# A change to a kernel

A Trainium2 kernel in raw Bass. Each change is traced through the code before it is run; then its result is given, and at the end why.

## The inputs

The reference program's inputs, by name, type and shape:

~~~text
x: float32 [8, 256, 512]
ctx_2048: float32 [8, 256, 512]
L0_attn_Wq: float32 [512, 2048]
L0_attn_Wk: float32 [512, 512]
L0_attn_Wv: float32 [512, 512]
L0_attn_Wo: float32 [2048, 512]
L0_attn_bo: float32 [512]
L0_xattn_ssm_kernel: float32 [32, 512]
L0_xattn_D: float32 [32]
L0_ffn_w_gate_up: float32 [4096, 512]
L0_ffn_w_proj: float32 [512, 2048]
~~~

## The kernel

This version passes the check below. Parts that the changes do not touch are left out, as marked.

~~~python
import itertools
from contextlib import ExitStack
import concourse.bass as bass
import numpy as np
from concourse import mybir
F32 = mybir.dt.float32
# ... lines 7 to 12 stand in the diff
AX_XY = mybir.AxisListType.XY
ABSMAX = bass.bass_isa.ReduceOp.absmax
P = 128
B, S, D = 8, 256, 512
TT = S // P
DB = D // P
NH, NG, DH = 32, 8, 64
REP = NH // NG
KV = NG * DH
HALF = DH // 2
K_UNITS = KV // (2 * P)
UNITS = K_UNITS + NG
LATE = 3
EARLY = UNITS - LATE
KEY_UNITS = {0: 0, 5: 1}
QUERY_UNITS = {n: g for g, n in enumerate(n for n in range(UNITS) if n not in KEY_UNITS)}
UNIT_OF_KEYS = {j: n for n, j in KEY_UNITS.items()}
UNIT_OF_QUERIES = {g: n for n, g in QUERY_UNITS.items()}
CB = NH * DH // P
CAUSAL = S + P
HM, HD = 32, 8
ND = HD // 2
NP = HD * ND + HD // 2
WRAP = HD + ND - 1
LB = D // P
HID = 4 * D
HB = HID // P
GROUP = 64
AHEAD = 4
SHARES = B - 1
WQT = 7
GUT, FIRST_GUT = 5, 2
# ... lines 45 to 65 left out
def decoder_layer(nc, x, ctx_pairs, wq, wk, wv, wo, bo, kern, dcoef, w_gu, w_p, rope_cos, rope_sin, key_bias, query_bias,
                  ident, out):
    x2_d = nc.dram_tensor("x2_scratch", (B * S, D), F32).ap()
    halves_d = nc.dram_tensor("unit_halves", (UNITS, 4, HALF, REP, S), F16).ap()
    kpad_d = nc.dram_tensor("kernel_padded", (HM, P + D), F32).ap()
    guq_d = nc.dram_tensor("gate_up_ternary", (2 * HID, D), BF16).ap()
    pq_d = nc.dram_tensor("proj_ternary", (D, HID), BF16).ap()
# ... lines 73 to 81 left out
    with ExitStack() as stack:
        def sem(name):
            return stack.enter_context(nc.semaphore(name))
# ... lines 85 to 90 left out
        ln_mv = sb("ln_mv", [P, TT, 2])
# ... lines 92 to 97 left out
        with ExitStack() as p1:
            sb1 = sb_in(p1)
            w_hi = sb1("w_hi", [P, DB, NH * DH + 2 * KV], F16)
            w_lo = sb1("w_lo", [P, DB, NH * DH + 2 * KV], F16)
            hT_halves = sb1("hT_halves", [P, 2 * DB, S], F16)
            xin = sb1("xin", [P, TT, D])
            parts = sb1("parts", [P, RING, 2, 2, S])
            ctx_hi = sb1("ctx_hi", [P, CB, S], F16)
            ctx_lo = sb1("ctx_lo", [P, CB, S], F16)
            xres = sb1("xres", [P, TT, D])
            ctx32 = sb1("ctx32", [P, 2, 2, S])
            q_both = sb1("q_both", [P, NH, S], F16)
            q_high = sb1("q_high", [P, NH, S], F16)
            k_high = sb1("k_high", [P, NG, S], F16)
            k_low = sb1("k_low", [P, NG, S], F16)
            halves = sb1("halves", [P, 2, 2, 2, S], F16)
            cos_s = sb1("cos_s", [P, S])
            sin_s = sb1("sin_s", [P, S])
            region_o = sb1("region_o", [P, CB * D])
# ... lines 117 to 119 left out
            bo_s = sb1("bo_s", [P, D])
            rinv = sb1("rinv", [P, S // SQ])
            wmax = sb1("wmax", [P, SCALES])
            wmax_piece = sb1("wmax_piece", [P, O_PIECES // 2])
            wmax_row = sb1("wmax_row", [P, O_PIECES])
            wtop = sb1("wtop", [P, SCALES])
            wpow = sb1("wpow", [P, SCALES])
            winv = sb1("winv", [P, SCALES])
            wscale = sb1("wscale", [P, SCALES])
            cap_scale = sb1("cap_scale", [P, Q_PIECES])
            dist_scale = sb1("dist_scale", [P, Q_PIECES])
            undo_o = sb1("undo_o", [P, 1])
            dcol = sb1("dcol", [HM, 1])
            gthr = sb1("gthr", [P, WQT, 512 // GROUP])
            gscale = sb1("gscale", [P, WQT, 512 // GROUP], BF16)
            key_sum = sb1("key_sum", [P, 2, REP, P])
            w_bf = sb1("w_bf", [P, WQT, 512], BF16)
            wffn = sb1("wffn", [P, WQT, 512])
        with ExitStack() as p2:
            sb2 = sb_in(p2)
            x2r = sb2("x2r", [P, B * TT, D])
            hbuf = sb2("hbuf", [P, 2 * TT, D])
            ln2_var = sb2("ln2_var", [P, B * TT])
            ln2_rstd = sb2("ln2_rstd", [P, B * TT])
            kv = sb2("kv", [P, 2, LB * B, NP])
            cpair = sb2("cpair", [P, AHEAD, LB * B, WRAP])
            toep = sb2("toep", [P, AHEAD, D])
            outT = sb2("outT", [P, LB, B, HM, HD])
            with ExitStack() as p2a:
                sb2a = sb_in(p2a)
                qT = sb2a("qT", [P, LB, B, HM, WRAP])
# ... lines 151 to 158 stand in the diff
                silu = sb3("silu", [P, 2, 2 * S])
                odd_halves = sb3("odd_halves", [P, 2 * DB, S], F16)
                token_halves = sb3("token_halves", [P, TT, 2, D], F16)
                sqsum = sb3("sqsum", [P, 2, 2 * S])
                sumT = sb3("sumT", [P, S])
                mean = sb3("mean", [P, S // SQ])
                rms = sb3("rms", [P, S // SQ])
                rmsT = sb3("rmsT", [P, S])
                ones = sb3("ones", [P, P])
                square = toep[:, 0:2, :]
                pairs = cpair[:].rearrange("p a c n -> p (a c n)").bitcast(F16)
                even_hi, even_lo = [pairs[:, v * DB * S:(v + 1) * DB * S].rearrange("p (k s) -> p k s", k=DB) for v in range(2)]
                even_halves = pairs[:, 0:2 * DB * S].rearrange("p (k s) -> p k s", k=2 * DB)
                h3_halves = (even_halves, odd_halves)
                h3_hi, h3_lo = (even_hi, odd_halves[:, 0:DB]), (even_lo, odd_halves[:, DB:])
                tail_hi, tail_lo = [guT[:, k, :].bitcast(F16).rearrange("p (c s) -> p c s", c=HB) for k in range(2)]
                hn_lo = kv[:].rearrange("p a c n -> p (a c n)").bitcast(F16)[:, 0:HB * S].rearrange("p (c s) -> p c s", c=HB)
        hT_hi, hT_lo = hT_halves[:, 0:DB], hT_halves[:, DB:]
        row_halves = parts[:, RING - 1].rearrange("p a h s -> p (a h s)").bitcast(F16).rearrange("p (i v d) -> p i v d", i=TT, v=2)
        wq_raw = region_o[:].rearrange("p (k n) -> p k n", k=DB)
        wo_parts = region_o[:].bitcast(F16).rearrange("p (c v r n) -> p c v r n", v=2, c=O_PIECES, n=D)
        wo_hi = [wo_parts[:, c, 0] for c in range(O_PIECES)]
        wo_lo = [wo_parts[:, c, 1] for c in range(O_PIECES)]
        wo_slots = region_o[:].rearrange("p (c r n) -> p c r n", c=O_PIECES, n=D)
        wo_raw = ([wo_slots[:, c + O_SHIFT] for c in range(O_PIECES - O_SHIFT)]
                  + [wffn[:, 2 * c + 2:2 * c + 4, :] for c in range(O_SHIFT)])
        wk_raw = region_c[:, 0:DB * KV].rearrange("p (k n) -> p k n", k=DB)
        wv_raw = region_c[:, DB * KV:2 * DB * KV].rearrange("p (k n) -> p k n", k=DB)
        scores_end = 3 * REP * CAUSAL
        sc = region_c[:, 0:scores_end].rearrange("p (n c) -> p n c", n=3)
        rsumT = region_c[:, scores_end + S:]
# ... lines 190 to 193 left out
        key_bias_s = xres[:, 0, 0:S // 2].bitcast(F16)
        kpad = ctx_lo[0:HM, CB // 2:].rearrange("p c s -> p (c s)").bitcast(F32)[:, 0:P + D]
# ... lines 196 to 271 left out
        sums_filled = sem("sums_filled")
        rsum_turned = sem("rsum_turned")
        rsum_inverted = sem("rsum_inverted")
        rsum_done = sem("rsum_done")
        ctx_hi_done = sem("ctx_hi_done")
        ctx_lo_done = sem("ctx_lo_done")
        pv_free = sem("pv_free")
        wo_filled = sem("wo_filled")
        wo_undone = sem("wo_undone")
        x2_ready = sem("x2_ready")
        x2_mv_done = sem("x2_mv_done")
        x2_stored = sem("x2_stored")
        w_rounded = sem("w_rounded")
        quant_step = sem("quant_step")
        spread_done = sem("spread_done")
        quant_stored = sem("quant_stored")
        x2r_in = [sem(f"x2r_in{n}") for n in range(2)]
        tern_in = sem("tern_in")
        qT_free = sem("qT_free")
        qT_last_free = sem("qT_last_free")
        h2_done = sem("h2_done")
        t2_filled = sem("t2_filled")
        qT_done = sem("qT_done")
        toep_in = [sem(f"toep_in{p}") for p in range(AHEAD)]
        kv_ready = sem("kv_ready")
        y_filled = sem("y_filled")
        y_first_filled = sem("y_first_filled")
        y_free = sem("y_free")
        halved = sem("halved")
        mix_done = sem("mix_done")
        ones_done = sem("ones_done")
        first_staged = sem("first_staged")
# ... lines 304 to 309 stand in the diff
        h3_hi_done = sem("h3_hi_done")
        h3_lo_done = sem("h3_lo_done")
        h3_in = sem("h3_in")
        up_filled = sem("up_filled")
        silu_done = sem("silu_done")
        hid_done = sem("hid_done")
        square_done = sem("square_done")
        sqsum_done = sem("sqsum_done")
        sqsum_joined = sem("sqsum_joined")
        sum_filled = sem("sum_filled")
        sum_turned = sem("sum_turned")
        rms_turned = sem("rms_turned")
        mean_done = sem("mean_done")
        rms_done = sem("rms_done")
        hn_done = sem("hn_done")
        hn_hi_done = sem("hn_hi_done")
        hn_lo_done = sem("hn_lo_done")
        down_filled = sem("down_filled")
        y_done = sem("y_done")
        out_stored = sem("out_stored")
        N_ROPE = 2
        FIRST_QUANT_STORES, QUANT_STORES = 16 * (1 + FIRST_PT), 16 * (1 + WQT - GUT)
        FIRST_LOADS, LOADS = 16 * (1 + FIRST_PT // PT_OF_BLOCK), 16 * 2
        STEPS = NG + 2
# ... lines 334 to 339 stand in the diff
        PLACED_K, PLACED_Q = 16 * 3, 16 * 2
        QUANT_STEPS = 11
        THRESHOLDS, DIGITS = 4, 8
        TURN = 512
        GU_TURNS = 2 * HID // TURN
        TURNS = GU_TURNS + HID // TURN
        SC_BANKS, PV_BANKS, SUM_BANK, WO_BANKS = (0, 1, 2), (3, 6), 7, (4, 5)
        def unit_bank(n):
            return SC_BANKS[(n + 2) % 3] if n < EARLY else WO_BANKS[(n - EARLY) % 2]
        FIRST_BANKS = (2, 0, 1, 5, 6, 3, 4, 5, 4, 5)
        AHEAD_BANKS = (4, 5, 4)
        def pv_bank(g):
            return PV_BANKS[g % 2]
        STORES = UNITS // 2
        X2_BANKS, X2_EARLY = SC_BANKS, (B - 1) * TT
        X2_LOADS = (range(0, 6), range(6, X2_EARLY))
        X2_BEHIND_OUTPUT = {3: range(0, 3), 5: range(8, 11), 6: range(11, X2_EARLY)}
        X2_BEHIND_VALUES = {6: range(3, 5), 7: range(5, 8)}
        X2_BEHIND_NORMALISE = {4: range(0, 4), 5: range(4, 7), 6: range(7, 9), 7: range(9, X2_EARLY)}
        def x2_bank(n):
            return X2_BANKS[n % 3] if n < X2_EARLY else (PV_BANKS[1], SUM_BANK)[n - X2_EARLY]
        def turned_x2(n):
            heads = slice(n % TT * (HM // TT), (n % TT + 1) * (HM // TT))
            return (bank[:, x2_bank(n), :].rearrange("p (l h r) -> p l h r", l=LB, r=HD), qT[:, :, n // TT, heads, :])
        LAST_X2 = B * TT - 1
        passed = sem("passed")
        def wait_apart(eng, signal, value):
            eng.wait_ge(signal, value)
            eng.sem_inc(passed, 1)
        block = stack.enter_context(nc.Block())
        @block.sync
        def _(sp):
# ... lines 372 to 417 left out
            sp.dma_start(kpad[:, P:P + D], kern).then_inc(kern_in, 16)
# ... lines 419 to 470 left out
            def load_head(h, p):
                src = bass.AP(kpad_d.tensor, h * (P + D) + 1, [[1, P], [1, D]])
# ... lines 473 to 502 left out
                late_units(b)
                store_ffn(b - 1)
                next_share(b)
                next_inputs(b)
            store_x2(B - 3)
            late_units(B - 2)
            store_ffn(B - 3)
            next_share(B - 2)
            next_residual(B - 2, 4 * TT * (B - 2) + 2 * TT)
            turn_rows(B - 1)
            place_early(B - 1)
            store_x2(B - 2)
            place_units(B - 1, range(EARLY, EARLY + 1))
            next_residual(B - 1, 4 * TT * (B - 1) + 2 * TT)
            for n in range(EARLY + 1, UNITS):
                place_units(B - 1, range(n, n + 1))
            def load_x2(n):
                tiles = slice(X2_LOADS[n].start, X2_LOADS[n].stop)
                rows = x2_d[tiles.start * P:tiles.stop * P]
                sp.dma_start(x2r[:, tiles, :], rows.rearrange("(n p) d -> p n d", p=P)).then_inc(x2r_in[n], 16)
            sp.wait_ge(unit_filled, UNITS * B)
            for n in range(2):
                load_x2(n)
            for h in range(AHEAD):
                load_head(h, h)
            store_ffn(SHARES - 1)
            with sp.Fori(0, HM // AHEAD - 1) as n:
                for p in range(AHEAD):
                    sp.wait_ge(y_filled, AHEAD * n + p + 1)
                    load_head(AHEAD * n + p + AHEAD, p)
            def turn_halves(b, p):
                for i in range(TT):
# ... lines 535 to 551 stand in the diff
            for i in range(TT):
                sp.wait_ge(y_done, TT * (B - 1) + i + 1)
                sp.dma_start(out_t[B - 1, :, i, :], x2r[:, TT * (B - 1) + i, :]).then_inc(out_stored, 16)
            sp.wait_ge(out_stored, 16 * (B - 1 + TT))
        @block.tensor
        def _(pe):
            def split_product(dst, pairs, first, last):
                n = len(pairs)
                for k, ((lh, ll), (rh, rl)) in enumerate(pairs):
                    pe.matmul(dst, lh, rh, start=first and k == 0, stop=False)
                    pe.matmul(dst, lh, rl, start=False, stop=False)
                    mm = pe.matmul(dst, ll, rh, start=False, stop=last and k == n - 1)
                return mm
            def turn(b, i, to=0):
                pe.wait_ge(ln_done, TT * b + i + 1)
                for k in range(DB):
                    mm = pe.transpose(bank[:, to + i, k * P:(k + 1) * P], xin[:, i, k * P:(k + 1) * P], ident_s[:])
                mm.then_inc(t_filled, 1)
            def feature_tile(dst, col):
                return split_product(dst, [((w_hi[:, k, col:col + P], w_lo[:, k, col:col + P]), (hT_hi[:, k, :], hT_lo[:, k, :]))
                                           for k in range(DB)], True, True)
            def project(b, n, first=False, to=None, between=None):
                if n == 0 and not first and to is None:
                    pe.wait_ge(hT_in, 16 * TT * (b - 1))
                elif n == 0:
                    pe.wait_ge(hT_lo_done, TT * (b + 1))
                elif to is not None and n == 2:
                    pe.wait_ge(unit_turned, UNITS * b + 1)
                elif first and n in (6, 7):
                    pe.wait_ge(v_ready, n - 5)
                elif first and n >= 8:
                    pe.wait_ge(unit_turned, n - 1)
# ... lines 584 to 684 left out
            def turn_x2(n):
# ... lines 686 to 688 left out
                for k in range(LB):
# ... lines 690 to 787 left out
            def convolve(h, n):
                pe.wait_ge(kv_ready, h + 1)
                convolve_some(n, slice(0, B), range(LB)).then_inc(y_filled, 1)
# ... lines 791 to 805 left out
            with pe.Fori(1, HM // AHEAD - 1) as q:
# ... lines 807 to 809 left out
            for n in range(AHEAD - 1):
                pe.wait_ge(y_free, HM - AHEAD + n - 1)
                convolve(HM - AHEAD + n, n)
            def turn_out_tile(i, to):
                for k in range(LB):
                    mm = pe.transpose(bank[:, to + i, k * P:(k + 1) * P], stage[:, k, i * P:(i + 1) * P], ident_s[:])
                mm.then_inc(to_filled, 1)
# ... lines 817 to 852 left out
                            pe.matmul(dst, guT[:, k, col:col + P], h3_hi[p][:, k, :], start=(k == 0), stop=False)
                            mm = pe.matmul(dst, guT[:, k, col:col + P], h3_lo[p][:, k, :], start=False, stop=(k == DB - 1))
                mm.then_inc(up_filled, 1)
            def sum_squares(b, p, tail=False):
                pe.wait_ge(sqsum_joined, b + 1)
                if not tail:
                    pe.wait_ge(y_done, TT * b)
                pe.matmul(bank[:, 0 if tail else 4, 0:S], ones[:], sqsum[:, p, 0:S], start=True, stop=True).then_inc(sum_filled, 1)
            def down(b, last=False, tail=False):
                hi, lo, to = (tail_hi, tail_lo, 6) if tail else (hn_hi, hn_lo, 4)
                for c in range(HB):
                    if c == TAIL_SUM_AT and last:
                        sum_squares(b + 1, 1, tail=True)
                    if c % 4 == 0:
                        pe.wait_ge(hn_lo_done, 4 * b + c // 4 + 1)
                    for i in range(TT) if not tail or c < TAIL_BOTH else ():
                        pe.matmul(bank[:, to + i, :], hi[:, c, i * P:(i + 1) * P], pT[:, c, :], start=(c == 0), stop=False)
                        mm = pe.matmul(bank[:, to + i, :], lo[:, c, i * P:(i + 1) * P], pT[:, c, :], start=False,
                                       stop=(c == HB - 1))
                        if c == HB - 1:
                            mm.then_inc(down_filled, 1)
                for i in range(TT) if tail else ():
                    for c in range(TAIL_BOTH, HB):
                        pe.matmul(bank[:, to + i, :], hi[:, c, i * P:(i + 1) * P], pT[:, c, :], start=False, stop=False)
                        mm = pe.matmul(bank[:, to + i, :], lo[:, c, i * P:(i + 1) * P], pT[:, c, :], start=False,
                                       stop=(c == HB - 1))
                    mm.then_inc(down_filled, 1)
            def ffn(b, p, first=False, last=False, turned=True):
                for n in range(HB // 2):
                    if first and n == 0:
                        first_up()
                    else:
# ... lines 885 to 891 stand in the diff
                if not first:
                    down(b - 1, last)
            pe.wait_ge(y_free, HM - 2)
            pe.wait_ge(kv_ready, HM)
            convolve_some(AHEAD - 1, slice(0, 1), range(LB)).then_inc(y_first_filled, 1)
            pe.wait_ge(y_free, HM - 1)
            pe.wait_ge(first_staged, 1)
            turn_out_tile(0, FIRST_OUT)
            pe.wait_ge(first_mixed, 2)
            convolve_some(AHEAD - 1, slice(1, B), (3,))
            pe.wait_ge(staged, 1)
            turn_out_tile(1, FIRST_OUT)
            convolve_some(AHEAD - 1, slice(1, B), (2, 1))
            turn_h3_tile(0, 0, FIRST_TURN3)
            convolve_some(AHEAD - 1, slice(1, B), (0,)).then_inc(y_filled, 1)
            turn_h3_tile(0, 1, FIRST_TURN3)
            pe.wait_ge(tern_in, 16 * TURNS)
            ffn(0, 0, first=True, turned=False)
            pe.wait_ge(ones_done, 1)
            ffn(1, 1, turned=False)
            with pe.Fori(1, B // 2 - 1) as i:
                ffn(2 * i, 0)
                ffn(2 * i + 1, 1)
            ffn(B - 2, 0)
            ffn(B - 1, 1, last=True)
            down(B - 1, tail=True)
        @block.scalar
        def _(act):
            def high(b, i, at=0):
                act.wait_ge(t_filled, TT * b + i + 1)
                act.activation(hT_hi[:, :, i * P:(i + 1) * P], bank[:, at + i, :].rearrange("p (k s) -> p k s", k=DB),
# ... lines 923 to 930 left out
            def sum_wo_rows(c):
                act.wait_ge(wo_in[c], 16)
                n = WO_BY_ROWS.index(c)
# ... lines 934 to 951 left out
            def high_unit(b, n, first=False):
# ... lines 953 to 955 left out
                act.copy(halves[:, n % 2, 0], parts[:, n % RING, 0]).then_inc(unit_hi_done, 1)
            def round_share(f):
                act.wait_ge(wffn_in, LOADS * f + FIRST_LOADS)
                act.copy(w_bf[:], wffn[:]).then_inc(w_rounded, 1)
            def spread(f, what, dst, step, tiles):
                act.wait_ge(quant_step, QUANT_STEPS * f + step)
                act.copy(dst[:, tiles].rearrange("p t (n c) -> p t n c", c=GROUP),
# ... lines 963 to 997 left out
            def take_x2(n):
                act.wait_ge(t2_filled, n + 1)
                src, dst = turned_x2(n)
                act.copy(dst[:, :, :, 0:HD], src)
                act.copy(dst[:, :, :, HD:WRAP], src[:, :, :, 0:WRAP - HD]).then_inc(qT_free, 1)
# ... lines 1003 to 1075 left out
                    if step == NG + 1:
                        for c in range(O_SHIFT):
                            high_wo(c)
                high_ctx(0, NG - 1, True)
                high_wo(O_SHIFT)
                for n in range(len(AHEAD_BANKS), EARLY):
                    for c in range(2 * n - 3, 2 * n - 1):
                        if c < O_PIECES:
                            high_wo(c)
                    if n == EARLY - 2:
                        for tiles in HALVES:
                            spread(0, gthr, w_cut, THRESHOLDS, tiles)
                    if n == EARLY - 1:
                        act.wait_ge(wo_lo_done, O_PIECES)
                        for tiles in HALVES:
                            spread(0, gscale, w_by, THRESHOLDS, tiles)
                    high_unit(1, n)
            first_batch()
            with act.Fori(1, B - 1) as b:
                attend(b)
            last_batch()
            act.wait_ge(quant_stored, QUANT_STORES * (SHARES - 1) + FIRST_QUANT_STORES)
            for n in range(TURNS):
                act.wait_ge(y_filled, n * (HM // TURNS) + 2)
                if n:
                    act.wait_ge(tern_in, 16 * n)
                if n < GU_TURNS:
                    rows = slice(n * TURN, (n + 1) * TURN)
                    act.dma_start_transpose(guT[:, :, rows], guq_d[rows]).then_inc(tern_in, 16)
                else:
                    cols = slice((n - GU_TURNS) * TURN, (n - GU_TURNS + 1) * TURN)
                    act.dma_start_transpose(pT[:, cols.start // P:cols.stop // P, :], pq_d[:, cols]).then_inc(tern_in, 16)
# ... lines 1108 to 1113 stand in the diff
                    act.activation(h3_hi[p][:, :, i * P:(i + 1) * P], bank[:, at + i, :].rearrange("p (k s) -> p k s", k=DB),
                                   ACT.Copy, scale=ACT_SCALE).then_inc(h3_hi_done, 1)
            def square_of(b, p, n, first):
                act.wait_ge(hid_done, HB // 2 * b + n + 1)
                if n >= 2 or not first:
                    act.wait_ge(sqsum_done, HB // 2 * b + n - 1)
                act.activation(square[:, n % 2], hid[:, p, 2 * n:2 * n + 2, :].rearrange("p a s -> p (a s)"),
                               ACT.Square).then_inc(square_done, 1)
            def high_hidden(b, p, q, hi=hn_hi):
                act.wait_ge(hn_done, 4 * b + q + 1)
# ... lines 1124 to 1131 stand in the diff
                    if first and n == FIRST_OUT_AT - 1:
                        act.wait_ge(mix_done, HM + 1)
                        stage_out(b + 1)
                    if n:
# ... lines 1136 to 1141 stand in the diff
                if not first and not last:
                    for i in range(TT):
                        act.wait_ge(h3_done, TT * (b + 1) + i + 1)
                        act.activation(token_halves[:, i, 0], hbuf[:, i, :], ACT.Copy, scale=ACT_SCALE).then_inc(h3_hi_done, 1)
            def stage_first(i):
                heads = slice(i * (HM // TT), (i + 1) * (HM // TT))
                act.copy(stage.rearrange("p l (h r) -> p l h r", r=HD)[:, :, heads, :],
                         outT[:, :, 0, heads, :]).then_inc((first_staged, staged)[i], 1)
            act.wait_ge(mix_done, HM // TT + 1)
            stage_first(0)
            act.wait_ge(first_mixed, 3)
            stage_first(1)
            high3(0, 0, FIRST_TURN3)
            act.activation(first_silu[:], ident_s[:, 0:1], ACT.Silu)
            act.wait_ge(y_free, HM)
            ffn(0, 0, first=True)
            ffn(1, 1)
            with act.Fori(1, B // 2 - 1) as i:
                ffn(2 * i, 0)
                ffn(2 * i + 1, 1)
            ffn(B - 2, 0)
            ffn(B - 1, 1, last=True)
            for q in range(4):
                high_hidden(B - 1, 1, q, tail_hi)
        @block.vector
        def _(dve):
            def statistics(src, i, n, mv):
                dve.bn_stats(ln_stats[:, i, :], src).then_inc(ln_step, 1)
                wait_apart(dve, ln_step, 2 * n + 1)
                dve.bn_aggr(mv, ln_stats[:, i, :]).then_inc(ln_step, 1)
            def standardise(dst, src, i, n, done):
                dve.wait_ge(rstd_done, n + 1)
                dve.tensor_scalar(dst, src, ln_mv[:, i, 0:1], ln_rstd[:, i:i + 1], ALU.subtract, ALU.mult).then_inc(done, 1)
            def prepare(b, at):
                dve.wait_ge(xin_in, 16 * (b + 1))
                for i in range(TT):
                    statistics(xin[:, i, :], i, at + i, ln_mv[:, i, :])
# ... lines 1179 to 1215 left out
            def output(b, i, dst=None):
# ... lines 1217 to 1219 left out
                scratch = ctx32[:].rearrange("p a h s -> p (a h s)")[:, i * D:(i + 1) * D]
                dve.scalar_tensor_tensor(scratch, bank[:, WO_BANKS[i], :], undo_o[:], bo_s[:], ALU.mult, ALU.add
                                         ).then_inc(wo_undone, 1)
                dve.wait_ge(wo_undone, TT * b + i + 1)
                dve.tensor_tensor(xres[:, i, :] if dst is None else dst, xres[:, i, :], scratch, ALU.add).then_inc(x2_ready, 1)
# ... lines 1225 to 1270 left out
            def largest_of_wo(c):
                n = WO_BY_MAX.index(c)
# ... lines 1273 to 1283 left out
            def statistics_of_x2(i, at):
                statistics(xres[:, i, :], i, at + i, x2_mv[:, i, :])
            def find_thresholds(f):
                base = QUANT_STEPS * f
                dve.wait_ge(w_rounded, f + 1)
                dve.tensor_reduce(gthr[:], w_bf[:].rearrange("p t (n c) -> p t n c", c=GROUP), AX_X, ALU.add,
# ... lines 1290 to 1300 left out
            def find_below(f):
                base = QUANT_STEPS * f + THRESHOLDS
                dve.wait_ge(quant_step, base + 1)
                dve.tensor_tensor(w_cut, w_bf[:], w_cut, ALU.add).then_inc(quant_step, 1)
# ... lines 1305 to 1308 left out
            def scale_digits(f, part):
# ... lines 1310 to 1316 left out
                else:
                    dve.tensor_tensor(w_ternary, w_bf[:], w_by, ALU.add).then_inc(quant_step, 1)
# ... lines 1319 to 1358 left out
            def standardise_x2(n):
# ... lines 1360 to 1368 left out
                dve.tensor_scalar(hbuf[:, n % (2 * TT), :], x2r[:, n, :], ln2_mv[:, n, 0:1], ln2_rstd[:, n:n + 1],
                                  ALU.subtract, ALU.mult).then_inc(h2_done, 1)
            def last_batch():
# ... lines 1372 to 1390 left out
                for i in range(TT):
                    output(b, i, x2r[:, X2_EARLY + i, :])
                for i in range(TT):
                    dve.wait_ge(x2_ready, TT * b + i + 1)
                    n = X2_EARLY + i
                    statistics(x2r[:, n, :], i, (2 * B - 1) * TT + i, ln2_mv[:, n, :])
                for n in range(X2_EARLY, B * TT):
                    standardise_x2(n)
            def first_batch():
# ... lines 1400 to 1432 left out
                dve.tensor_tensor(kpad[:, P:P + 1], kpad[:, P:P + 1], dcol[:], ALU.add).then_inc(kpad_step, 1)
# ... lines 1434 to 1495 left out
            def mix(h, p, first=False):
                dve.wait_ge(y_filled, h + 1)
                mix_behind(h, p, slice(0, LB * B))
                if not first:
                    dve.wait_ge(mix_done, h)
                mix_ahead(h, p, slice(0, LB * B)).then_inc(y_free, 1)
            def views(h, p, b):
                y = bank[:, 4 * p:4 * p + 4, :].rearrange("p l (b x) -> p (l b) x", b=B)
                q = qT[:, :, :, bass.ds(h, 1), :].rearrange("p l b a r -> p (l b) (a r)")
                return y[:, b], q[:, b], prod[:, p, b]
            def windows(v, offset, by):
                return bass.AP(v.tensor, v.offset + offset, [*v.ap[0:-1], *by])
            def mix_behind(h, p, b):
                y, q, slots = views(h, p, b)
                behind = ND * HD
                same = windows(q, 0, [[0, ND - 1], [1, HD]])
                dve.tensor_tensor(windows(slots, behind + 1, [[HD + 1, ND - 1], [1, HD]]), windows(y, HD, [[HD, ND - 1], [1, HD]]),
                                  same, ALU.mult)
                opposite = windows(y, ND * HD, [[1, ND]])
                dve.tensor_tensor(windows(slots, behind, [[HD + 1, ND]]), opposite, windows(q, ND, [[1, ND]]), ALU.mult)
                dve.tensor_tensor(windows(slots, HD * HD - ND, [[1, ND]]), opposite, windows(q, 0, [[1, ND]]), ALU.mult)
            def mix_ahead(h, p, b):
                y, q, slots = views(h, p, b)
                ahead = [[HD, ND], [1, HD]]
                return dve.tensor_tensor(windows(slots, 0, ahead), windows(y, 0, ahead), windows(q, 0, [[1, ND], [1, HD]]), ALU.mult)
            def gather(h, p, b=slice(0, LB * B), terms=ND):
                if terms == ND:
                    dve.wait_ge(halved, h + 1)
                slots = views(h, p, b)[2]
                out = outT[:, :, :, bass.ds(h, 1), :].rearrange("p l b a r -> p (l b) (a r)")[:, b]
                return dve.tensor_reduce(out, windows(slots, 0, [[1, HD], [HD, terms]]), AX_X, ALU.add)
            mix(0, 0, first=True)
            mix(1, 1, first=True)
            gather(0, 0).then_inc(mix_done, 1)
            with dve.Fori(1, HM // 2 - 1) as hp:
                for p in range(2):
                    mix(2 * hp + p, p)
                    gather(2 * hp + p - 1, 1 - p).then_inc(mix_done, 1)
            mix(HM - 2, 0)
            def residual_tile(b, i, at=OUT):
                tok = x2r[:, bass.ds(TT * b + i, 1), :].rearrange("p a d -> p (a d)")
                dve.wait_ge(to_filled, TT * b + i + 1)
                dve.tensor_tensor(tok, bank[:, at + i, :], tok, ALU.add).then_inc(x3_done, 1)
                wait_apart(dve, x3_done, TT * b + i + 1)
                statistics(tok, i, 2 * B * TT + TT * b + i, ln_mv[:, i, :])
# ... lines 1541 to 1546 stand in the diff
                    standardise(hbuf[:, i, :], tok, i, B + 3 + b, h3_done)
            def low3(b, p, at=OUT):
                for i in range(TT):
                    dve.wait_ge(h3_hi_done, TT * b + i + 1)
                    dve.scalar_tensor_tensor(h3_lo[p][:, :, i * P:(i + 1) * P], bank[:, at + i, :].rearrange("p (k s) -> p k s", k=DB),
                                             ACT_SCALE, h3_hi[p][:, :, i * P:(i + 1) * P], ALU.mult, ALU.subtract
                                             ).then_inc(h3_lo_done, 1)
            def gated(b, p, n):
                dve.wait_ge(silu_done, HB // 2 * b + n + 1)
                dve.scalar_tensor_tensor(hid[:, p, 2 * n:2 * n + 2, :].rearrange("p a s -> p (a s)"), bank[:, 2 + n % 2, :],
                                         1.0 / ACT_SCALE, silu[:, n % 2], ALU.mult, ALU.mult).then_inc(hid_done, 1)
            def mean_square(b, at=4):
                dve.wait_ge(sum_filled, b + 1)
                dve.transpose(sumT[:], bank[:, at, 0:S]).then_inc(sum_turned, 1)
                wait_apart(dve, sum_turned, b + 1)
                dve.tensor_scalar(mean[:], sumT[:].rearrange("p (n c) -> p n c", c=SQ)[:, :, 0], 1.0 / (HID * ACT_SCALE ** 2),
                                  RMS_EPS / ACT_SCALE ** 2, ALU.mult, ALU.add).then_inc(mean_done, 1)
            def spread_rms(b):
                wait_apart(dve, rms_done, b + 1)
                dve.transpose(rmsT[:], rms[:].unsqueeze(2).to_broadcast([P, S // SQ, SQ])).then_inc(rms_turned, 1)
            def scaled(b, p, q):
                if q == 0:
                    dve.wait_ge(rms_turned, b + 1)
                    dve.wait_ge(square_done, HB // 2 * (b + 1))
                h = hid[:, p, 4 * q:4 * q + 4, :]
                dve.tensor_tensor(h, h, rmsT[:].unsqueeze(1).to_broadcast([P, 4, S]), ALU.mult).then_inc(hn_done, 1)
            def low_hidden(b, p, q, hi=hn_hi, lo=hn_lo):
                dve.wait_ge(hn_hi_done, 4 * b + q + 1)
                rows = slice(4 * q, 4 * q + 4)
                dve.tensor_tensor(lo[:, rows, :], hid[:, p, rows, :], hi[:, rows, :], ALU.subtract).then_inc(hn_lo_done, 1)
            def finish(b, at=4):
                for i in range(TT):
                    tok = x2r[:, bass.ds(TT * b + i, 1), :].rearrange("p a d -> p (a d)")
                    dve.wait_ge(down_filled, TT * b + i + 1)
                    dve.scalar_tensor_tensor(tok, bank[:, at + i, :], 1.0 / ACT_SCALE, tok, ALU.mult, ALU.add).then_inc(y_done, 1)
            def ffn(b, p, first=False, last=False):
                for n in range(HB // 2):
                    if first and n == FIRST_OUT_AT + 1:
                        residual(b + 1)
                    if first and n == FIRST_OUT_AT + 2:
                        residual_standardised(b + 1)
                    if first and n == FIRST_TURN3_AT + 1:
                        low3(b + 1, 1 - p)
                    if n == 2 and not first:
                        spread_rms(b - 1)
                    if not first and 2 <= n < 6:
                        scaled(b - 1, 1 - p, n - 2)
                    gated(b, p, n)
                    if first and n == 0:
                        gather(HM - 2, 0, others)
                        gather(HM - 1, 1, others).then_inc(mix_done, 2)
                        dve.wait_ge(mix_done, HM + 1)
                        dve.memset(ones[:], 1.0).then_inc(ones_done, 1)
                    if not first and 2 <= n < 6:
                        low_hidden(b - 1, 1 - p, n - 2)
# ... lines 1602 to 1608 stand in the diff
                        dve.wait_ge(h3_hi_done, TT * (b + 1) + i + 1)
                        dve.scalar_tensor_tensor(token_halves[:, i, 1], hbuf[:, i, :], ACT_SCALE, token_halves[:, i, 0],
                                                 ALU.mult, ALU.subtract).then_inc(h3_lo_done, 1)
                if not (first or last):
                    finish(b - 1)
            one, others = slice(0, LB * B, B), slice(1, LB * B)
            gather(HM - 3, 1, one).then_inc(first_mixed, 1)
            dve.wait_ge(y_first_filled, 1)
            mix_behind(HM - 1, 1, one)
            dve.wait_ge(first_mixed, 1)
            mix_ahead(HM - 1, 1, one).then_inc(first_mixed, 1)
            dve.wait_ge(first_mixed, 2)
            gather(HM - 1, 1, one, terms=HD)
            gather(HM - 2, 0, one, terms=HD).then_inc(first_mixed, 1)
            residual_tile(0, 0, FIRST_OUT)
            residual_tile(0, 1, FIRST_OUT)
            for i in range(TT):
                standardise(hbuf[:, i, :], x2r[:, i, :], i, B + 2 + i, h3_done)
            low3(0, 0, FIRST_TURN3)
            gather(HM - 3, 1, others).then_inc(mix_done, 1)
            dve.wait_ge(y_filled, HM)
            mix_behind(HM - 1, 1, others)
            dve.wait_ge(mix_done, HM - 1)
            mix_ahead(HM - 1, 1, others).then_inc(y_free, 1)
            ffn(0, 0, first=True)
            ffn(1, 1)
            with dve.Fori(1, B // 2 - 1) as i:
                ffn(2 * i, 0)
                ffn(2 * i + 1, 1)
            ffn(B - 2, 0)
            ffn(B - 1, 1, last=True)
            mean_square(B - 1, at=0)
# ... lines 1641 to 1648 left out
        def _(pool):
            def deviation(n, steps=None, mv=ln_mv, var=ln_var, rstd=ln_rstd, tiles=slice(0, TT)):
                wait_apart(pool, ln_step, 2 * TT * (n + 1) if steps is None else steps)
                v, r = var[:, tiles], rstd[:, tiles]
                pool.tensor_scalar(v, mv[:, tiles, 1], LN_EPS, None, ALU.add).then_inc(var_done, 1)
# ... lines 1654 to 1659 left out
            def add_parts(b, n):
                slot = parts[:, n % RING]
                pool.wait_ge(unit_turned, UNITS * b + n + 1)
                pool.tensor_tensor(slot[:, 0], slot[:, 0], slot[:, 1], ALU.add).then_inc(unit_summed, 1)
            def mask(b, g):
                wait_apart(pool, exp_done, NG * b + g + 1)
                for s in (sc_first[:, g % 3, :, 0:P], sc_second[:, g % 3]):
                    last = pool.affine_select(s, s, pattern=[[0, REP], [1, P]],
                                              compare_op=ALU.is_ge, fill=0.0, base=0, channel_multiplier=-1)
                last.then_inc(masked, 1)
            def add_keys(b, g):
# ... lines 1671 to 1674 left out
                pool.tensor_tensor(key_sum[:, g % 2], sc_first[:, g % 3, :, P:S], sc_second[:, g % 3], ALU.add).then_inc(keys_added, 1)
# ... lines 1676 to 1679 left out
            def keep_x2(b, steps):
                wait_apart(pool, ln_step, steps)
                pool.tensor_copy(ln2_mv[:, bass.ds(TT * b, TT), :], x2_mv[:]).then_inc(x2_mv_done, 1)
# ... lines 1683 to 1699 left out
            def products(n):
                p = n % 2
                c = cpair[:, n]
                ahead = bass.AP(c.tensor, c.offset, [c.ap[0], [WRAP, LB * B], [1, ND], [1, HD]])
                here = c[:, :, 0:HD].unsqueeze(2).to_broadcast([P, LB * B, ND, HD])
# ... lines 1705 to 1769 left out
            def halve(h, p):
                pool.wait_ge(y_free, h + 1)
                slots = prod[:, p]
                pool.tensor_tensor(slots[:, :, 0:ND * HD], slots[:, :, 0:ND * HD], slots[:, :, ND * HD:], ALU.add
# ... lines 1774 to 1780 left out
            with pool.Fori(1, HM // AHEAD) as q:
# ... lines 1782 to 1787 left out
            halve(HM - 2, 0)
            def accumulate(b, p, n):
# ... lines 1790 to 1792 left out
                else:
                    pool.wait_ge(sqsum_done, HB // 2 * b + n)
                    pool.tensor_tensor(sqsum[:, p], sqsum[:, p], square[:, n % 2], ALU.add).then_inc(sqsum_done, 1)
                if n == HB // 2 - 1:
                    pool.wait_ge(sqsum_done, HB // 2 * (b + 1))
                    pool.tensor_tensor(sqsum[:, p, 0:S], sqsum[:, p, 0:S], sqsum[:, p, S:], ALU.add).then_inc(sqsum_joined, 1)
# ... lines 1799 to 1801 left out
            def ffn(b, p, first=False, last=False):
                for n in range(HB // 2):
                    if n == (FIRST_OUT_AT + 1 if first else HB // 2 - 1) and not last:
# ... lines 1805 to 1810 left out
            halve(HM - 1, 1)
            pool.wait_ge(mix_done, HM + 1)
# ... lines 1813 to 1818 left out
            ffn(B - 1, 1, last=True)
# ... lines 1820 to 1835 left out
    return cos, sin, key_bias, query_bias, np.eye(P, dtype=np.float32)
def kernel(x, ctx_2048, L0_attn_Wq, L0_attn_Wk, L0_attn_Wv, L0_attn_Wo, L0_attn_bo, L0_xattn_ssm_kernel, L0_xattn_D,
# ... lines 1838 to 1840 left out
    def by_units(w):
        return np.asarray(w).reshape(D, -1, REP, HALF, 2).transpose(0, 1, 4, 3, 2).reshape(D, -1)
    def by_halves(w):
        return np.asarray(w).reshape(NG, REP, 2, SQ, D).transpose(0, 2, 1, 3, 4).reshape(NH * DH, D)
    c = np.asarray(ctx_2048).reshape(B, HM, HD, LB, P).transpose(1, 4, 3, 0, 2)[:, ::-1]
    c = np.concatenate([c, c[..., 0:WRAP - HD]], axis=-1).reshape(HM, P, LB * B, WRAP)
# ... lines 1847 to 1855 left out
    out = nc.dram_tensor("out", (B, S, D), F32, kind="ExternalOutput").ap()
# ... lines 1857 to 1859 left out
~~~

## The check

Each version is built for the chip and then run in the instruction-level simulator with its race detector on. The run must end, and the outputs must be finite and agree with the reference within bounds. A version can fail by a data race, a semaphore race, a deadlock, NaN or inf, wrong values, a read of memory that it has not written, or a refusal by the build. The simulator fills memory that was never written with NaN and refuses most reads of bytes that still belong to an earlier tile.

## Change 1, to the kernel above

~~~diff
--- before.py
+++ after.py
@@ -7,6 +7,7 @@
 F16 = mybir.dt.float16
 BF16 = mybir.dt.bfloat16
 I32 = mybir.dt.int32
+U16 = mybir.dt.uint16
 ALU = mybir.AluOpType
 ACT = mybir.ActivationFunctionType
 AX_X = mybir.AxisListType.X
@@ -151,8 +152,12 @@
                 prod = sb2a("prod", [P, 2, LB * B, HD * HD])
                 guT = sb2a("guT", [P, DB, 2 * HID], BF16)
                 pT = sb2a("pT", [P, HB, D], BF16)
+                out_planes = sb2a("out_planes", [P, TT, 2, LB, P], U16)
+                token_planes = sb2a("token_planes", [P, TT, 2, D], U16)
+                out_rows = sb2a("out_rows", [P, TT, D])
             with ExitStack() as p3:
                 sb3 = sb_in(p3)
+                outT16 = outT[:].bitcast(U16)
                 stage = hbuf[:, TT:, :].rearrange("p a d -> p (a d)").rearrange("p (l s) -> p l s", l=LB)
                 hid = sb3("hid", [P, 2, HB, S])
                 hn_hi = sb3("hn_hi", [P, HB, S], F16)
@@ -304,6 +309,9 @@
         first_mixed = sem("first_mixed")
         staged = sem("staged")
         to_filled = sem("to_filled")
+        planes_done = sem("planes_done")
+        planes_in = sem("planes_in")
+        rows_done = sem("rows_done")
         x3_done = sem("x3_done")
         h3_done = sem("h3_done")
         t3_filled = sem("t3_filled")
@@ -334,6 +342,7 @@
         WO_AFTER = 5
         WO_SEEN = 4
         OUT_AT = HB // 2 - 3
+        ROWS_AT = (3, 4)
         FIRST_OUT_AT, FIRST_TURN3_AT = 3, 6
         FIRST_OUT, FIRST_TURN3, OUT = 0, 2, 6
         TAIL_SUM_AT, TAIL_BOTH = 5, 3 * HB // 4
@@ -535,17 +544,26 @@
                     wait_apart(sp, h3_lo_done, TT * b + i + 1)
                     sp.dma_start_transpose(h3_halves[p][:, :, i * P:(i + 1) * P],
                                            token_halves[:, i].rearrange("p v d -> p (v d)")).then_inc(h3_in, 16)
+            def turn_planes(b):
+                for i in range(TT):
+                    wait_apart(sp, planes_done, TT * (b - 2) + i + 1)
+                    sp.dma_start_transpose(token_planes[:, i].bitcast(F16).rearrange("p v (l d) -> p (v l) d", d=P),
+                                           out_planes[:, i].bitcast(F16).rearrange("p v l s -> p (v l s)")).then_inc(planes_in, 16)
             def store_rows(b):
                 sp.wait_ge(y_done, TT * (b + 1))
                 sp.dma_start(out_t[b], x2r[:, bass.ds(TT * b, TT), :]).then_inc(out_stored, 16)
             sp.wait_ge(tern_in, 16 * TURNS)
+            turn_planes(2)
             turn_halves(2, 0)
             store_rows(0)
             with sp.Fori(1, B // 2 - 1) as i:
+                turn_planes(2 * i + 1)
                 turn_halves(2 * i + 1, 1)
                 store_rows(2 * i - 1)
+                turn_planes(2 * i + 2)
                 turn_halves(2 * i + 2, 0)
                 store_rows(2 * i)
+            turn_planes(B - 1)
             turn_halves(B - 1, 1)
             store_rows(B - 3)
             store_rows(B - 2)
@@ -885,7 +903,7 @@
                         up(b, p, n, not first or n >= 2, turned)
                     if n == 1 and not first:
                         sum_squares(b - 1, 1 - p)
-                    if n == (FIRST_OUT_AT if first else OUT_AT) and not last:
+                    if first and n == FIRST_OUT_AT:
                         turn_out(b + 1)
                     if first and n == FIRST_TURN3_AT:
                         turn_h3(b + 1)
@@ -1108,6 +1126,15 @@
             def stage_out(b):
                 act.copy(stage.rearrange("p l (h r) -> p l h r", r=HD),
                          outT[:, :, bass.ds(b, 1), :, :].rearrange("p l a h r -> p l (a h) r")).then_inc(staged, 1)
+            def split_out(b):
+                for i in range(TT):
+                    tokens = outT16[:, :, bass.ds(b, 1), i * (HM // TT):(i + 1) * (HM // TT)]
+                    act.copy(out_planes[:, i].rearrange("p v l s -> p l s v"),
+                             tokens.rearrange("p l a h (r v) -> p l (a h r) v", v=2)).then_inc(planes_done, 1)
+            def join_rows(b, i):
+                act.wait_ge(planes_in, 16 * (TT * (b - 2) + i + 1))
+                act.wait_ge(x3_done, TT * (b - 1) + i + 1)
+                act.copy(out_rows[:, i].bitcast(U16).rearrange("p (d v) -> p v d", v=2), token_planes[:, i]).then_inc(rows_done, 1)
             def high3(b, p, at=OUT):
                 for i in range(TT):
                     act.wait_ge(t3_filled, TT * b + i + 1)
@@ -1124,8 +1151,7 @@
                 act.copy(hi[:, 4 * q:4 * q + 4, :], hid[:, p, 4 * q:4 * q + 4, :]).then_inc(hn_hi_done, 1)
             def ffn(b, p, first=False, last=False):
                 if not (first or last):
-                    act.wait_ge(to_filled, TT * (b + 1))
-                    stage_out(b + 1)
+                    split_out(b + 1)
                 for n in range(HB // 2):
                     act.wait_ge(up_filled, HB // 2 * b + n + 1)
                     act.activation(silu[:, n % 2], bank[:, n % 2, :], ACT.Silu, scale=1.0 / ACT_SCALE).then_inc(silu_done, 1)
@@ -1136,6 +1162,8 @@
                         square_of(b, p, n - 1, first)
                     if not first and 2 <= n < 6:
                         high_hidden(b - 1, 1 - p, n - 2)
+                    if n in ROWS_AT and not (first or last):
+                        join_rows(b + 1, ROWS_AT.index(n))
                     if first and n == FIRST_TURN3_AT:
                         high3(b + 1, 1 - p)
                 square_of(b, p, HB // 2 - 1, first)
@@ -1541,6 +1569,13 @@
             def residual(b):
                 for i in range(TT):
                     residual_tile(b, i)
+            def residual_of_rows(b):
+                for i in range(TT):
+                    tok = x2r[:, bass.ds(TT * b + i, 1), :].rearrange("p a d -> p (a d)")
+                    dve.wait_ge(rows_done, TT * (b - 2) + i + 1)
+                    dve.tensor_tensor(tok, out_rows[:, i], tok, ALU.add).then_inc(x3_done, 1)
+                    wait_apart(dve, x3_done, TT * b + i + 1)
+                    statistics(tok, i, 2 * B * TT + TT * b + i, ln_mv[:, i, :])
             def residual_standardised(b):
                 for i in range(TT):
                     tok = x2r[:, bass.ds(TT * b + i, 1), :].rearrange("p a d -> p (a d)")
@@ -1602,7 +1637,7 @@
                     if n == 1 and not first:
                         mean_square(b - 1)
                     if n == OUT_AT + 1 and not (first or last):
-                        residual(b + 1)
+                        residual_of_rows(b + 1)
                 if not first and not last:
                     residual_standardised(b + 1)
                     for i in range(TT):
~~~

### Trace

1. The diff, in order.
- U16 is named.
- `out_planes`, `token_planes` and `out_rows` are added after `pT`, with `outT16` as a view of `outT`.
- The semaphores `planes_done`, `planes_in` and `rows_done` are added, and `ROWS_AT = (3, 4)`.
- SP gains `turn_planes(b)`: two DMA transposes, each raising `planes_in` by 16.
- PE keeps `turn_out` only in the first ffn.
- ScalarE gains `split_out` and `join_rows`. The `to_filled` wait and `stage_out` leave the middle ffns.
- VectorE uses `residual_of_rows`, which reads `out_rows` instead of banks 6 and 7.

2. Space. Each new tensor takes 4096 bytes, so growth is 12288. The p2 list is x2r 32768, hbuf 8192, the two ln2 tensors 128, kv 9216, cpair 5632, toep 8192, outT 32768, qT 45056, prod 16384, guT 32768 and pT 16384. That is 207488, and 219776 after the change. The printed p1 tensors, with `region_c` at least 20480, come to about 209920 + 4096*RING. Even RING = 2 gives 218112, and RING = 3 gives 222208. The passing kernel therefore already exceeds 208 KiB, and the ceiling in use must be nearer the 224 KiB active size (229376). The common base is not fully printed, but about 9600 bytes remain for it. No refusal is shown.

3. Does p3 reach the new tensors? The printed p3 tensors take about 60 KB, below qT plus prod (61440). They stay below `guT`, and the new tensors lie above `pT`. The p1 bytes underneath are the quantiser's tail buffers. ScalarE waits for the full `quant_stored` before the ternary transposes, and its first `split_out` comes in ffn(1). Closed.

4. Shapes of `split_out`. `outT16` is [128, 4, 8, 32, 16]. For i = 0 the slice is [128, 4, 1, 16, 16], rearranged to [128, 4, 128, 2]. The output `out_planes[:, i]` as `p l s v` is also [128, 4, 128, 2]. Heads 0 to 15 cover tokens 0 to 127. A uint16 value is at most 65535, so it is exact through ScalarE's fp32. Both sides are in SBUF.

5. Shapes of the transpose. The input is [128 channels, 1024] and the output [128 tokens, 8, 128]. This is the form of `turn_halves`, with block k going to `out[:, k, :]`. So `token_planes[s, v, l*128+d]` equals `out_planes[d, v, l, s]`. `join_rows` writes `(d v)` as `v d`, which restores low then high halves of each float. The values are right.

6. Is the float16 label a danger? The low halves of fp32 words include float16 NaN patterns. The transpose only moves 2-byte elements, and ScalarE reads them as U16, so the bits survive. Whether the simulator objects to such patterns in a DMA is not settled by the printed code. This stays a small risk.

7. Producer of `outT` for batches 2 to 7. `gather(..., others)` raises `mix_done`, and ScalarE in ffn(0) waits `mix_done, HM + 1` at n = 2. Every `split_out` follows on the same engine. This covers the removed waits for that read.

8. Counts of `planes_done`. In ffn(1), `split_out(2)` gives 1 and 2, and `turn_planes(2)` waits for 1 and 2. For batch 4, made in ffn(3), counts are 5 and 6, and the waits are 2*(4-2)+1 = 5 and 6. For batch 7, made in ffn(6), they are 11 and 12. The SP loop with i = 1, 2 covers batches 3 to 6, and 7 follows. `store_rows(0)` needs `y_done` 2, raised at the end of ffn(1), before ffn(2) needs `turn_planes(3)`. There is no cycle.

9. Reuse of buffers. `split_out(3)` overwrites `out_planes` after ScalarE passed `planes_in` 32 in ffn(1), the full total, so both transposes are complete. `token_planes` is rewritten only after `planes_done` 3, and ScalarE raises it after both joins. `out_rows` is guarded by `act.wait_ge(x3_done, TT * (b - 1) + i + 1)`: for b = 3, i = 0 it waits for 5, which is tile (2, 0). These close.

10. `residual_of_rows(2)` waits `rows_done` 1 and 2, raised at n = 3 and 4 of ffn(1), while VectorE reaches it at n = OUT_AT + 1 = 6. `x3_done` continues with 5 and 6 after batches 0 and 1. Banks 6 and 7 are next written by the tail `down`, far later. The planes and halves transposes are both issued from SP, so they are one stream, and the ScalarE transposes are ended by the `tern_in` wait.

11. Does `planes_in` at its first value name one transpose? `split_out(2)` raises `planes_done` to 2 before ScalarE reaches n = 3. SP passes both `wait_apart` calls and issues i = 0 and i = 1 with no wait on `planes_in` between them. Both increment `planes_in` by 16. `join_rows(2, 0)` then waits `planes_in` 16 and reads `token_planes[:, 0]`.

12. Could queue order close step 11? The Trainium skill's DMA page says that a DMA's 16 arrives as separate engine increments, that completion is not FIFO per issuing engine, and that two DMAs in flight on one semaphore can let the wait for the first pass early. Early increments of i = 1 can replace missing ones of i = 0. The `x3_done` wait orders VectorE only and says nothing about the transposes. No other line in `join_rows(b, 0)` closes it.

13. The pattern repeats: batch 4 waits for 80 with totals 80 and 96 in flight, and batch 7 for 176 with 192. The i = 1 waits are full totals (32, 96, 192) and are sound. Printed neighbours differ: `x2r_in` and `toep_in` are lists of semaphores, `hT_in` is waited in whole `16 * TT` groups, and `tern_in` is waited before the next transpose is issued.

14. Weighing. Shapes, values, space, order of phases and buffer reuse hold. The fault with a line behind it is the intermediate wait on `planes_in`, which increments of either transpose can meet. It is present in every middle ffn. The data race on `token_planes[:, 0]` is its consequence, so the semaphore race ranks first. The float16 patterns come second. The forecast is a semaphore race at the first `join_rows(2, 0)`.

Verdict before the run: it fails with a semaphore race (chance of passing: 30 in 100).

### Result

The version produced NaN or inf.

~~~text
NonfiniteError: out_planes has 2031 nan elements, 1.549530029296875%
~~~

## Trying a fix

Step 6 names the fault: 2031 NaNs at 1.5495% mean 131072 elements, one `out_planes[:, i]` read as F16; low halves give about 1/32 of half of them. The transposes must carry U16. Steps 11 to 13 name a second slip, the partial `planes_in` wait, mended too.

~~~diff
--- before.py
+++ after.py
@@ -548,6 +548,6 @@
                 for i in range(TT):
                     wait_apart(sp, planes_done, TT * (b - 2) + i + 1)
-                    sp.dma_start_transpose(token_planes[:, i].bitcast(F16).rearrange("p v (l d) -> p (v l) d", d=P),
-                                           out_planes[:, i].bitcast(F16).rearrange("p v l s -> p (v l s)")).then_inc(planes_in, 16)
+                    sp.dma_start_transpose(token_planes[:, i].rearrange("p v (l d) -> p (v l) d", d=P),
+                                           out_planes[:, i].rearrange("p v l s -> p (v l s)")).then_inc(planes_in, 16)
             def store_rows(b):
                 sp.wait_ge(y_done, TT * (b + 1))
@@ -1133,5 +1133,5 @@
                              tokens.rearrange("p l a h (r v) -> p l (a h r) v", v=2)).then_inc(planes_done, 1)
             def join_rows(b, i):
-                act.wait_ge(planes_in, 16 * (TT * (b - 2) + i + 1))
+                act.wait_ge(planes_in, 16 * TT * (b - 1))
                 act.wait_ge(x3_done, TT * (b - 1) + i + 1)
                 act.copy(out_rows[:, i].bitcast(U16).rearrange("p (d v) -> p v d", v=2), token_planes[:, i]).then_inc(rows_done, 1)
~~~

As U16 every pattern is a finite integer, and shapes, bytes and element size stay the same. The wait becomes 32 for batch 2 and 192 for batch 7, the full totals, and the next pair is issued only after the next `split_out`, so no uncounted increment is in flight and no cycle arises. The main risk is a build refusal of a transpose on an integer type; a hidden race elsewhere is the smaller one. Chance of passing: 77 in 100.

The patched version passed the check.

The run shows that the NaN stop is gone and that the build takes a U16 transpose; the patched version was not run on a chip. For the NaN, dropping `bitcast(F16)` only quiets the check: the same bytes move. "must carry U16" is too strong, since the message faults only the float label. No run tested the `join_rows` wait alone; it gives up overlap of tile 0's join with tile 1's transpose. One semaphore per tile would keep that.

## Why change 1 failed

The deciding rule comes from the message: the simulator checks the values of a DMA transpose's float-typed source, even though the instruction only moves them. The data are finite fp32 words under a wrong label, stopped likely at the first transpose.

Before the change these lines were safe because `stage_out` copied `outT` as fp32 and the transpose ran on TensorE, also as fp32. The transposes of `token_halves` read real float16 values. The Trainium skill's DMA page describes the transpose as reordering 2-byte data and lists bf16 and fp16 for the ucode-transpose path.

The trace in hindsight. Step 6 reached the cause and dropped it: "Whether the simulator objects to such patterns in a DMA is not settled by the printed code." The check lists "NaN or inf" among its failures, and does not limit it to the outputs. Counting float16 NaN patterns among the low halves of a tile would have shown them to be practically certain. Step 14 then put this second, against the order of events: the first transpose reads its source before `join_rows(2, 0)` can pass.

Steps 11 to 13 hold. An increment that a wait does not count is safe when it is ordered after the wait or after the increments counted, and those of tile 1's transpose are ordered after neither. That is a separate hazard for a chip, which neither run showed. The patched version lacks it, since it waits for the full total of each batch. The `planes_done` counts of step 8 and the reuse guards of step 9 recount correctly.

To carry over. When a change moves raw bits, such as the halves of fp32 words, through a DMA transpose, check the dtype label of each operand: under a float16 label, about 3% of low halves are NaN patterns, and the simulator stops on them even though only bits are moved.
